# A change to a kernel

A Trainium2 kernel in raw Bass. Each change is traced through the code before it is run; then its result is given, and at the end why.

## The inputs

From the reference program:

~~~python
kernel_name = 'mk_cond_resid_d1_seqx_r2_324d77'
_drawn_inputs = setup_inputs
def setup_inputs(seed: int=0):
    np.random.seed(seed)
    _w = jnp.asarray
    def _rec_inputs():
        import jax
        import jax.numpy as jnp
        _rk = jax.random.key(seed)
        x = 7.22e-05 + 1 * jax.random.normal(jax.random.fold_in(_rk, 1), (16, 512, 1024), jnp.float32)
        _lenS = 512 - jax.random.randint(jax.random.fold_in(_rk, 7), (16,), 0, max(1, 512 // 4) + 1, jnp.int32)
        _lenS2 = 512 - jax.random.randint(jax.random.fold_in(_rk, 8), (16,), 0, max(1, 512 // 4) + 1, jnp.int32)
        cond_2048 = jax.random.bernoulli(jax.random.fold_in(_rk, 11), 0.5063, (16, 1024)).astype(jnp.float32)
        return (x, cond_2048)
    x, cond_2048 = _rec_inputs()
    def _L0_cond_setup():
        import jax, jax.numpy as jnp
        import numpy as np
        NH = 8
        NEG = -1e+30
        key = jax.random.key(seed)
        k1, k2, k3, k4 = jax.random.split(key, 4)
        B, D, T = (4, 512, 1024)
        x = jax.random.normal(k1, (B, D, T), dtype=jnp.float32)
        mask = jax.random.randint(k2, (B, T), 0, 2).astype(jnp.float32)
        lim = float(np.sqrt(6.0 / (D + D)))
        Wq = jax.random.uniform(k3, (D, D), dtype=jnp.float32, minval=-lim, maxval=lim)
        Wo = jax.random.uniform(k4, (D, D), dtype=jnp.float32, minval=-lim, maxval=lim)
        return {'x': x, 'mask': mask, 'Wq': Wq, 'Wo': Wo}
    _L0_cond_all = _L0_cond_setup()
    _L0_cond_in = {k: v for k, v in _L0_cond_all.items() if k in ('Wq', 'Wo')}
    del _L0_cond_all
    return {'x': x, 'cond_2048': cond_2048, 'L0_cond_Wq': _L0_cond_in['Wq'], 'L0_cond_Wo': _L0_cond_in['Wo']}
def setup_inputs(seed=0):
    import zlib
    import numpy as np
    out = dict(_drawn_inputs(seed))
    spreads = {}
    factors = {}
    for name, (base, spread) in spreads.items():
        noise = np.random.default_rng([zlib.crc32(name.encode()), seed]).standard_normal(out[name].shape)
        drawn = base * np.exp(spread * noise) if base else spread * noise
        out[name] = jnp.asarray(drawn.astype(out[name].dtype))
    for name, factor in factors.items():
        out[name] = (out[name] * factor).astype(out[name].dtype)
    return out
~~~

## The kernel

This version passes the check below. Parts that the changes do not touch are left out, as marked.

~~~python
from contextlib import ExitStack
import concourse.bass as bass
from concourse import mybir
P = 128
F32 = mybir.dt.float32
F32R = mybir.dt.float32r
BF16 = mybir.dt.bfloat16
F16 = mybir.dt.float16
I32 = mybir.dt.int32
ALU = mybir.AluOpType
ACT = mybir.ActivationFunctionType
AX = mybir.AxisListType
HEADS = 8
DK = 64
PAIRS = HEADS // 2
NEG = -1e30
SLOTS = 4
OPA, OPB, OPY, OPX = range(4)
class Form:
    def __init__(self, name, NT, R, T, NP, NA, NC, keeps_q):
        self.name, self.NT, self.R, self.T = name, NT, R, T
        self.C = NT * R
        self.H = self.C // 2
        self.NTALL = -(-T // R)
        self.RL = T - R * (self.NTALL - 1)
        self.NTAIL = self.NTALL - NT
        self.NP, self.NA, self.NC = NP, NA, NC
        self.late_scale = NT < 6
        self.keeps_q = keeps_q
    def rows(self, k):
        return self.RL if k == self.NTALL - 1 else self.R
def misc_jobs(form, has_prev, has_next):
    NT = form.NT
    table = {(h, k): [] for h in range(HEADS) for k in range(NT)}
    for h in range(HEADS):
        if h % 2 == 1 and (h < 7 or has_next):
            table[h, 0].append(("V", ((h + 1) // 2, 0)))
            table[h, 1].append(("V", ((h + 1) // 2, 1)))
        if h > 0 or has_prev:
            table[h, 2].append(("L", h - 1))
    for at, pair in (((0, 3), (2, 1)), ((1, 3), (3, 0)), ((2, 3), (3, 1)), ((4, 1), (4, 0)), ((4, 3), (4, 1)),
                     ((5, 3), (5, 0)), ((6, 3), (5, 1)), ((7, 3), (6, 0))):
        if at < (4, 0) or has_next:
            table[at].append(("proj", pair))
    if has_prev:
        for k, at in enumerate(out_steps(form)):
            table[at].append(("out", k))
    if has_next:
        for k in range(NT):
            table[3, k].append(("xT", k))
        table[6, 0].append(("xbar", 0))
        table[6, 1].append(("w", 0))
    for h in range(HEADS - 1 + has_next):
# ... lines 54 to 57 left out
TWO_PARTS = ("proj", "out", "w")
LATE = ("proj", "out", "w", "mT")
def out_steps(form):
    return [(1, 1), (1, 3), (1, 4), (2, 0), (2, 2)] if form.NT == 5 else \
        [(0, 5), (0, 5), (0, 6), (0, 6), (0, 7), (0, 7), (1, 1), (1, 3)]
def pool_jobs(form, has_prev, has_next):
    NT, NTAIL = form.NT, form.NTAIL
    table = {(h, k): [] for h in range(HEADS) for k in range(NT)}
    steps = list(table)
    scatters = [steps[steps.index(at) + 2] for at in out_steps(form)]
    gathers = [max(steps[steps.index(at) + 2], (1, 4)) for at in scatters]
    if has_prev:
        for i, at in enumerate(scatters):
# ... lines 71 to 83 left out
def vector_jobs(form, has_prev, has_next):
    table = {(h, k, a): [] for h in range(HEADS) for k in range(form.NT) for a in range(2)}
    for h in range(HEADS):
        if h > 0 or has_prev:
            for quarter, at in enumerate([(2, 1), (3, 0), (3, 1), (4, 0)]):
                table[(h, *at)].append(("reciprocal", quarter))
            table[h, 4, 1].append(("scale", 0))
            if not form.late_scale:
                table[h, 4, 1].append(("scale", 1))
        if form.late_scale and (h > 1 or has_prev):
            table[h, 0, 0].append(("scale", 1))
    if has_next:
        table[2, 3, 1].append(("masks", 0))
        table[2, 4, 1].append(("zero_masked", 0))
        steps = [(h, *at) for h in (4, 5) for at in ((0, 1), (1, 0), (1, 1), (2, 0), (3, 0))]
        for i in range(1, form.NTALL):
            table[steps[i - 1]].append(("sum_tokens", i))
# ... lines 101 to 105 left out
def tail_jobs(form):
    return [("L", -1, 0)] + [("out", k, 0) for k in range(form.NT)]
# ... lines 108 to 110 left out
        for i, (name, arg, back) in enumerate(jobs):
# ... lines 112 to 115 left out
        steps = list(table)
# ... lines 117 to 126 left out
    at = len(front)
# ... lines 128 to 131 left out
    last, end = give_table(tables[2], at, one_later(end))
    tail, _ = give(tail_jobs(form), at + count(tables[2]), one_later(end))
    return front, first, mid, last, tail
def at_least(eng, sem, value):
    if not isinstance(value, int) or value > 0:
        eng.wait_ge(sem, value)
# ... lines 138 to 141 left out
def attention_kernel(nc, x_rows, mask_t, wq, wqT, woT, out_rows, B, T, D):
    KD = D // P
    TT = T // P
    forms = [Form("small", 5, 108, T, 4, 2, 2, True), Form("middle", 5, 116, T, 4, 2, 2, True), Form("full", 8, 128, T, 2, 1, 1, False)]
    SCALE = float(DK) ** -0.5
    with ExitStack() as ctx:
        def sb(name, shape, dt, stack=ctx):
            return stack.enter_context(nc.sbuf_tensor(name, shape, dt))
        def psum(name, shape, dt):
            return ctx.enter_context(nc.psum_tensor(name, shape, dt))
        def sem(name):
            return ctx.enter_context(nc.semaphore(name))
        ST = [psum(f"scores{i}", [P, 512], F32) for i in range(3)]
        MX = [psum(f"max_scores{i}", [P, 512], F32) for i in range(2)]
        CT = psum("ctx_psum", [P, 512], F32)
        MB = [psum(f"misc{i}", [P, 512], F32) for i in range(2)]
        wqT_sb = sb("wqT_sb", [P, KD, D], F32)
        woT_sb = sb("woT_sb", [P, KD, D], F32)
        G = sb("G", [P, KD, D], F32)
        ident = sb("ident", [P, P], F32)
        identR = sb("identR", [P, P], F32R)
# ... lines 163 to 178 left out
        l_ready, out_ready = sem("l_ready"), sem("out_ready")
        exp_done, xT_kept, hi_done, v_kept = sem("exp_done"), sem("xT_kept"), sem("hi_done"), sem("v_kept")
        xbar_kept, w_kept, ct_kept, q_kept = sem("xbar_kept"), sem("w_kept"), sem("ct_kept"), sem("q_kept")
        mx_red, mcol_done, mrow_done, lo_done = sem("mx_red"), sem("mcol_done"), sem("mrow_done"), sem("lo_done")
        ctx_done, xv_done, xsum_step, mask_step = sem("ctx_done"), sem("xv_done"), sem("xsum_step"), sem("mask_step")
        out_step, out_done, rsum_done = sem("out_step"), sem("out_done"), sem("rsum_done")
        recip_step = sem("recip_step")
        pacc_step, idx_copied, tail_added = sem("pacc_step"), sem("idx_copied"), sem("tail_added")
        sp_passed, pool_passed = sem("sp_passed"), sem("pool_passed")
        dup = [sem(f"dup{i}") for i in range(SLOTS)]
# ... lines 189 to 203 left out
        for f, t in zip(forms, tensors):
            own = ExitStack()
            def keep(name, shape, dt, stack=own, t=t, f=f):
                t[name] = sb(f"{f.name}_{name}", shape, dt, stack)
            keep("xg", [P, 2, f.NTALL, D], F32)
            keep("xcT", [P, KD, f.C], F32)
            keep("idx", [P, B, f.NTALL], I32)
            keep("jidx", [P, f.NTALL], F32)
            keep("idx_cur", [P, 2, f.NTALL], I32)
# ... lines 213 to 229 left out
            keep("ops", [P, SLOTS, 4, f.C], F32R)
            keep("H", [P, 2, f.C], F32R)
            keep("L", [P, 2, f.C], F32R)
            if f.keeps_q:
                keep("Q", [P, 2, f.C], F32)
            keep("V", [P, 2, f.NT, P], F32)
            keep("Pt", [P, f.NP, 2, f.H], F32)
# ... lines 237 to 243 left out
            keep("mxp", [P, 2, f.NT, 2], F32)
            keep("mcol", [P, 2, f.NT], F32)
            keep("mrow", [f.NT, 2, f.R], F32R)
            if f is forms[-1]:
                over = ExitStack()
                wq_sb = sb("wq_sb", [P, KD, D], F32, over)
                over.close()
            keep("ctxT", [P, f.NC, KD, f.C], F32)
            own.close()
        block = ctx.enter_context(nc.Block())
        plans = [with_banks(f) for f in forms]
        def run_batches(eng, form, plan, batch, tail):
            front, first, mid, last, tail_plan = plan
            batch(0, 0, first, False, True)
            batch(1, 1, mid, True, True)
            with eng.Fori(2, B - 2, 2) as b:
                batch(b, 0, mid, True, True)
                batch(b + 1, 1, mid, True, True)
            batch(B - 2, 0, mid, True, True)
            batch(B - 1, 1, last, True, False)
            tail(tail_plan)
        def fitting_form(eng, body):
            eng.wait_ge(pos_done, 2)
            n = eng.value_load(n_max_i[0:1, 0:1], min_val=0, max_val=T)
            with eng.If(n <= forms[0].C):
                body(forms[0], tensors[0], plans[0])
            with eng.Else():
                with eng.If(n <= forms[1].C):
                    body(forms[1], tensors[1], plans[1])
                with eng.Else():
                    body(forms[2], tensors[2], plans[2])
        @block.sync
        def _(sp):
# ... lines 277 to 279 left out
            def body(f, t, plan):
                NT, R = f.NT, f.R
# ... lines 282 to 300 left out
                def batch(b, par, table, has_prev, has_next):
                    for h in range(HEADS):
                        s = HEADS * b + h
                        if h < HEADS - 1 or has_next:
                            put_max_row(s + 1, h + 1)
                        if h < HEADS - 3 or has_next:
                            copy_operands(s + 3, h + 3)
# ... lines 308 to 310 left out
        def _(pool):
# ... lines 312 to 323 left out
            def body(f, t, plan):
                NT, R, NTALL, NTAIL = f.NT, f.R, f.NTALL, f.NTAIL
# ... lines 326 to 362 left out
                def job(name, arg, b, par):
                    if name == "scatter":
                        wait_alone(pool, out_done, NT * (b - 1) + arg + 1, pool_passed)
                        scatter(1 - par, arg, scattered[arg])
                    elif name == "gather":
                        if arg <= NT:
                            copy_order(b + 1, 1 - par, arg)
                        gather(b + 1, 1 - par, arg)
                    elif name == "add_w":
                        add_w(b + 1, 1 - par, arg)
                    elif name == "scatter_tail":
                        scatter_tail(b + 1, 1 - par, arg)
                    elif name == "add_w_first":
                        add_w(b, par, arg)
                    elif name == "scatter_tail_first":
                        scatter_tail(b, par, arg)
# ... lines 379 to 392 left out
                    if k < NT:
                        copy_order(0, 0, k)
                    gather(0, 0, k)
                pool.wait_ge(idx_made, 2)
                nc.gpsimd.memset(t["ops"][DK:P, :, OPX, :].bitcast(F32), 0.0).then_inc(ops_cleared, 1)
                nc.gpsimd.memset(t["ops"][DK:P, :, OPY, :].bitcast(F32), 0.0).then_inc(ops_cleared, 1)
                pool.wait_ge(ops_cleared, 2)
                nc.gpsimd.memset(t["ops"][DK:DK + 1, :, OPY, :].bitcast(F32), 1.0).then_inc(ops_cleared, 1)
                def batch(b, par, table, has_prev, has_next):
                    jobs = pool_jobs(f, has_prev, has_next)
                    for h in range(HEADS):
                        for k in range(NT):
                            if k > 0:
                                add_tile(HEADS * b + h, h, k)
                            for name, arg in jobs[h, k]:
                                job(name, arg, b, par)
                def tail(jobs):
                    for i in range(NT):
                        pool.wait_ge(out_done, NT * (B - 1) + i + 1)
                        scatter((B - 1) % 2, i, scattered[i])
                    for i in range(NT):
                        pool.wait_ge(scattered[i], 16 * B)
                    for par in range(2):
                        at_least(pool, scattered_tail[par], 8 * NTAIL * B)
                run_batches(pool, f, plan, batch, tail)
            fitting_form(pool, body)
        @block.scalar
        def _(act):
            act.wait_ge(consts_made, 8)
            for k in range(KD):
                act.wait_ge(g_made, k + 1)
                nc.scalar.copy(G[:, k, :], MB[k % 2][:, 0:D]).then_inc(g_kept, 1)
            def body(f, t, plan):
                NT, R, C, H = f.NT, f.R, f.C, f.H
                def job(name, arg, bank, b, par):
                    if name == "xT":
                        act.wait_ge(xT_ready, NT * (b + 1) + arg + 1)
                        at_least(act, proj_ready, 2 * PAIRS * (b + 1))
# ... lines 431 to 441 left out
                    elif name == "proj":
# ... lines 443 to 448 left out
                        at_least(act, v_ready, 2 * p - 2)
                        cols = slice(half * H, half * H + H)
                        q = MB[bank][:, 0:H]
                        if f.keeps_q:
                            nc.scalar.copy(t["Q"][:, g % 2, cols], q).then_inc(q_kept, 1)
                            act.wait_ge(q_kept, 2 * p + half + 1)
                            q = t["Q"][:, g % 2, cols]
# ... lines 456 to 464 left out
                def keep_sums(s, bank):
                    act.wait_ge(l_ready, s + 1)
                    at_least(act, ctx_done, s)
                    nc.scalar.activation(t["rsum"][:], MB[bank][:, 0:H], ACT.Identity,
                                         bias=tiny[:, 0:1]).then_inc(rsum_done, 1)
                def keep_ctx(s, h):
                    act.wait_ge(pv_done, NT * (s + 1))
                    at_least(act, ctx_done, s)
                    nc.scalar.copy(t["ctxraw"][:], CT[:, 0:H]).then_inc(ct_kept, 1)
                for name, arg, bank, before in plan[0]:
                    job(name, arg, bank, 0 if name in ("proj", "V") else -1, 1)
                def batch(b, par, table, has_prev, has_next):
                    for h in range(HEADS):
                        s = HEADS * b + h
                        for k in range(NT):
                            if k == 1 and (h > 0 or has_prev):
                                keep_ctx(s - 1, h - 1)
                            n = NT * s + k
                            if h == 0 and k == 0:
                                act.wait_ge(mask_step, 3 * (b + 1))
                            at_least(act, pv_done, n - f.NP + 1)
                            ko, so = k - f.NP, s
                            while ko < 0:
                                ko, so = ko + NT, so - 1
                            at_least(act, pacc_step, (NT - 1) * so + max(ko, 1))
                            for half in range(2):
                                act.wait_ge(s_ready, 2 * n + half + 1)
                                nc.scalar.activation(t["Pt"][:R, (NT * h + k) % f.NP, half, :],
                                                     ST[(2 * (NT * h + k) + half) % 3][:R, 0:H], ACT.Exp,
                                                     bias=t["kbias"][:R, par, k:k + 1],
                                                     scale=SCALE).then_inc(exp_done, 1)
                            for name, arg, bank, before in table[h, k]:
                                if name == "L":
                                    keep_sums(s - 1, bank)
                                else:
                                    job(name, arg, bank, b, par)
                def tail(jobs):
                    keep_ctx(HEADS * B - 1, HEADS - 1)
                    keep_sums(HEADS * B - 1, jobs[0][2])
                run_batches(act, f, plan, batch, tail)
            fitting_form(act, body)
        @block.vector
        def _(dve):
# ... lines 508 to 530 left out
            def body(f, t, plan):
                NT, R, C, H, NTALL = f.NT, f.R, f.C, f.H, f.NTALL
# ... lines 533 to 594 left out
                def reduce_max(s, h, m):
                    dve.wait_ge(mx_ready, 2 * NT * s + m + 1)
                    nc.vector.tensor_reduce(t["mxp"][:R, h % 2, m // 2, m % 2:m % 2 + 1], MX[m % 2][:R, 0:H], AX.X,
                                            ALU.max).then_inc(mx_red, 1)
                    if m == 2 * NT - 1:
                        dve.wait_ge(mx_red, 2 * NT * (s + 1))
                        at_least(dve, mT_ready, s - 1)
                        nc.vector.tensor_reduce(t["mcol"][:R, h % 2, :], t["mxp"][:R, h % 2], AX.X, ALU.max,
                                                negate=True).then_inc(mcol_done, 1)
                def job(name, arg, bank, b, par, s):
                    if name == "mT":
                        h = arg
                        dve.wait_ge(mT_ready, s + 1)
                        at_least(dve, mrow_put[h % 2], 16 * ((HEADS // 2) * b + h // 2))
                        nc.vector.tensor_copy(t["mrow"][:, h % 2, :], MB[bank][:NT, 0:R]).then_inc(mrow_done, 1)
                    elif name == "proj":
                        g, half = arg
                        p = PAIRS * b + g
                        dve.wait_ge(hi_done, 2 * p + half + 1)
                        cols = slice(half * H, half * H + H)
                        q = t["Q"][:, g % 2, cols] if f.keeps_q else MB[bank][:, 0:H]
                        nc.vector.tensor_tensor(t["L"][:, g % 2, cols], q,
                                                t["H"][:, g % 2, cols].bitcast(F32), ALU.subtract).then_inc(lo_done, 1)
                    elif name == "out":
                        finish_tile(b - 1, 1 - par, arg, bank)
                    elif name == "xT":
                        if arg + 1 < NT:
                            zero_masked(b + 1, 1 - par, arg + 1)
                def reciprocal(s, quarter):
                    dve.wait_ge(rsum_done, s + 1)
                    cols = slice(H * quarter // 4, H * (quarter + 1) // 4)
                    nc.vector.reciprocal(t["rsum"][:, cols], t["rsum"][:, cols]).then_inc(recip_step, 1)
                def scale(s, h, b, par, half):
                    if half == 0:
                        dve.wait_ge(recip_step, 4 * (s + 1))
                        dve.wait_ge(ct_kept, s + 1)
                        if h == 0:
                            at_least(dve, out_ready, NT * (b - f.NC + 1))
                    r0, pr = DK * half, DK * (h % 2)
                    last = nc.vector.tensor_tensor(
                        t["ctxT"][pr:pr + DK, par % f.NC, h // 2, half * H:half * H + H],
                        t["rsum"][r0:r0 + DK, :], t["ctxraw"][r0:r0 + DK, :], ALU.mult)
                    if half == 1:
                        last.then_inc(ctx_done, 1)
                def alone(name, arg, b, par, h):
                    if name == "reciprocal":
                        reciprocal(HEADS * b + h, arg)
                    elif name == "scale":
                        if h < 0:
                            scale(HEADS * b + h, HEADS + h, b - 1, 1 - par, arg)
                        else:
                            scale(HEADS * b + h, h, b, par, arg)
                    elif name == "masks":
                        masks(b + 1, 1 - par)
                    elif name == "zero_masked":
                        zero_masked(b + 1, 1 - par, arg)
                    elif name == "sum_tokens":
                        sum_tokens(b + 1, 1 - par, arg)
# ... lines 653 to 670 left out
                for name, arg, bank, before in plan[0]:
                    if name == "mT":
                        for m in range(2 * NT):
                            reduce_max(0, 0, m)
                    job(name, arg, bank, -1 if name == "xT" else 0, 1 if name == "xT" else 0, 0)
                    if name == "mT":
                        for m in range(2 * NT):
                            reduce_max(1, 1, m)
                    if name == "proj" and arg[0] < 2:
# ... lines 680 to 682 left out
                def batch(b, par, table, has_prev, has_next):
                    extras = vector_jobs(f, has_prev, has_next)
                    late = []
                    for h in range(HEADS):
                        s = HEADS * b + h
                        for k in range(NT):
                            for a in range(2):
                                if h < HEADS - 2 or has_next:
                                    reduce_max(s + 2, h + 2, 2 * k + a)
                                due = [j for j in table[h, k] if j[0] not in LATE] if a == 1 else late
                                for name, arg, bank, before in due:
                                    job(name, arg, bank, b, par, s + 1 if name == "mT" else s - 1)
                                if a == 1:
                                    late = [j for j in table[h, k] if j[0] in LATE]
                                for name, arg in extras[h, k, a]:
                                    alone(name, arg, b, par, h - 1 if k > 0 else h - 2)
                    assert not late
                def tail(jobs):
                    if f.late_scale:
                        alone("scale", 1, B, B % 2, -2)
                    for name, arg, bank, before in jobs:
                        job(name, arg, bank, B, B % 2, HEADS * B - 1)
                        if name == "L":
                            for quarter in range(4):
                                alone("reciprocal", quarter, B, B % 2, -1)
                            for half in range(2):
                                alone("scale", half, B, B % 2, -1)
                run_batches(dve, f, plan, batch, tail)
            fitting_form(dve, body)
        @block.tensor
        def _(pe):
# ... lines 714 to 722 left out
            def body(f, t, plan):
                NT, R, C, H, NTALL = f.NT, f.R, f.C, f.H, f.NTALL
# ... lines 725 to 744 left out
                def tile_cols(i):
                    return slice(R * i, R * i + R)
                def half_cols(i):
                    return slice(H * i, H * i + H)
                def max_scores(s, s4, h, m):
                    ops = t["ops"][:, h % SLOTS]
                    if m == 0:
                        pe.wait_ge(dup[h % SLOTS], 96 * (s4 + 1))
# ... lines 753 to 780 left out
                    last.then_inc(pv_done, 1)
                def bank_left(name, arg, b):
                    if name == "xT":
                        at_least(pe, xT_kept, NT * (b + 1) + arg + 1)
                    elif name == "xbar":
                        at_least(pe, xbar_kept, b + 2)
                    elif name == "w":
                        at_least(pe, w_kept, b + 2)
                    elif name == "proj":
                        at_least(pe, q_kept if f.keeps_q else lo_done, 2 * (PAIRS * b + arg[0]) + arg[1] + 1)
                    elif name == "V":
                        at_least(pe, v_kept, 2 * (PAIRS * b + arg[0]) + arg[1] + 1)
                    elif name == "mT":
                        at_least(pe, mrow_done, HEADS * b + arg + 1)
                    elif name == "L":
                        at_least(pe, rsum_done, HEADS * b + arg + 1)
                    elif name == "out":
                        at_least(pe, out_step, NT * (b - 1) + arg + 1)
                def job(name, arg, bank, before, b, par, s, chunks=range(KD)):
                    mb = MB[bank]
                    if before and chunks[0] == 0:
                        bank_left(before[0], before[1], b + before[2])
# ... lines 803 to 822 left out
                    elif name == "proj":
                        g, half = arg
                        if chunks[0] == 0:
                            pe.wait_ge(xT_kept, NT * (b + g // PAIRS + 1))
                        for c in chunks:
                            last = nc.tensor.matmul(mb[:, 0:H], wqT_sb[:, c, P * (g % PAIRS):P * (g % PAIRS) + P],
                                                    t["xcT"][:, c, half_cols(half)], start=(c == 0), stop=(c == KD - 1))
                        if c == KD - 1:
                            last.then_inc(proj_ready, 1)
                    elif name == "V":
                        g, part = arg
                        pe.wait_ge(q_kept if f.keeps_q else lo_done, 2 * (PAIRS * b + g) + 2)
                        for i in range(min(4, NT - 4 * part)):
                            cols = tile_cols(4 * part + i)
                            if f.keeps_q:
                                last = nc.tensor.transpose(mb[:R, P * i:P * i + P], t["Q"][:, g % 2, cols], ident[:])
                                continue
                            nc.tensor.matmul(mb[:R, P * i:P * i + P], t["H"][:, g % 2, cols], identR[:],
# ... lines 841 to 852 left out
                        last.then_inc(l_ready, 1)
                    elif name == "out":
                        if chunks[0] == 0:
                            pe.wait_ge(ctx_done, HEADS * b)
                        for c in chunks:
                            last = nc.tensor.matmul(mb[:R, 0:D], t["ctxT"][:, (1 - par) % f.NC, c, tile_cols(arg)],
                                                    woT_sb[:, c, :], start=(c == 0), stop=(c == KD - 1))
                        if c == KD - 1:
                            last.then_inc(out_ready, 1)
                for (name, arg, bank, before), (_, _, b) in zip(plan[0], front_jobs(f)):
                    if before:
                        bank_left(*before)
                    if name == "mT":
# ... lines 866 to 878 left out
                def batch(b, par, table, has_prev, has_next):
                    for h in range(HEADS):
                        s = HEADS * b + h
                        for k in range(NT):
                            ahead = h < HEADS - 2 or has_next
                            if ahead:
                                max_scores(s + 2, 2 * b + (h + 2) // SLOTS, h + 2, 2 * k)
                            scores(s, (HEADS // 2) * b + h // 2, h, k)
                            misc(table[h, k], b, par, s, 0)
                            if ahead:
                                max_scores(s + 2, 2 * b + (h + 2) // SLOTS, h + 2, 2 * k + 1)
                            if k > 0:
                                times_values(s, PAIRS * b + h // 2, h, k - 1)
                            elif h > 0:
                                times_values(s - 1, PAIRS * b + (h - 1) // 2, h - 1, NT - 1)
                            elif has_prev:
                                times_values(s - 1, PAIRS * b - 1, HEADS - 1, NT - 1)
                            misc(table[h, k], b, par, s, 1)
                def tail(jobs):
                    times_values(HEADS * B - 1, PAIRS * B - 1, HEADS - 1, NT - 1)
                    for name, arg, bank, before in jobs:
                        job(name, arg, bank, before, B, B % 2, HEADS * B - 1)
                run_batches(pe, f, plan, batch, tail)
            fitting_form(pe, body)
def kernel(x, cond_2048, L0_cond_Wq, L0_cond_Wo):
# ... lines 904 to 907 left out
    B, D, T = x.shape
# ... lines 909 to 918 left out
    ins = [nc.dram_tensor(n, a.shape, F32, kind="ExternalInput").ap() for n, a in arrays.items()]
    out = nc.dram_tensor("out_rows", (B * T, D), F32, kind="ExternalOutput").ap()
# ... lines 921 to 924 left out
~~~

## The check

Each version is built for the chip and then run in the instruction-level simulator with its race detector on. The run must end, and the outputs must be finite and agree with the reference within bounds. A version can fail by a data race, a semaphore race, a deadlock, NaN or inf, wrong values, a read of memory that it has not written, or a refusal by the build. The simulator fills memory that was never written with NaN and refuses most reads of bytes that still belong to an earlier tile. The race detector takes semaphore waits and drains, with what follows from them, as order. Queue order serves between TensorE's matmuls and transposes, except in the row-tile case below; on another engine it does not order a compute instruction's write after an earlier compute instruction's read, whatever the distance. It also counts as data races, when nothing orders them, two engines on one PSUM bank and 32-partition quadrant, reads included; two matmuls from different row tiles of one tiling mode into one bank and quadrant; and two Pool instructions in which different Q7 cores both read or both write the same 16 partitions, the cores being counted from each operand's start partition. A wait on an engine's compute instruction covers its earlier compute instructions. Most reads of SBUF or PSUM bytes last written under another tensor's name are refused, padding included.

## Change 1, to the kernel above

~~~diff
--- before.py
+++ after.py
@@ -17,28 +17,28 @@
 SLOTS = 4
 OPA, OPB, OPY, OPX = range(4)
 class Form:
-    def __init__(self, name, NT, R, T, NP, NA, NC, keeps_q):
+    def __init__(self, name, NT, R, T, NP, NA, split):
         self.name, self.NT, self.R, self.T = name, NT, R, T
         self.C = NT * R
         self.H = self.C // 2
         self.NTALL = -(-T // R)
         self.RL = T - R * (self.NTALL - 1)
         self.NTAIL = self.NTALL - NT
-        self.NP, self.NA, self.NC = NP, NA, NC
-        self.late_scale = NT < 6
-        self.keeps_q = keeps_q
+        self.NP, self.NA = NP, NA
+        self.split = split
     def rows(self, k):
         return self.RL if k == self.NTALL - 1 else self.R
 def misc_jobs(form, has_prev, has_next):
     NT = form.NT
     table = {(h, k): [] for h in range(HEADS) for k in range(NT)}
+    steps = list(table)
     for h in range(HEADS):
         if h % 2 == 1 and (h < 7 or has_next):
             table[h, 0].append(("V", ((h + 1) // 2, 0)))
             table[h, 1].append(("V", ((h + 1) // 2, 1)))
         if h > 0 or has_prev:
             table[h, 2].append(("L", h - 1))
-    for at, pair in (((0, 3), (2, 1)), ((1, 3), (3, 0)), ((2, 3), (3, 1)), ((4, 1), (4, 0)), ((4, 3), (4, 1)),
+    for at, pair in (((0, 3), (2, 1)), ((1, 3), (3, 0)), ((2, 3), (3, 1)), ((4, 2), (4, 0)), ((4, 3), (4, 1)),
                      ((5, 3), (5, 0)), ((6, 3), (5, 1)), ((7, 3), (6, 0))):
         if at < (4, 0) or has_next:
             table[at].append(("proj", pair))
@@ -47,7 +47,7 @@
             table[at].append(("out", k))
     if has_next:
         for k in range(NT):
-            table[3, k].append(("xT", k))
+            table[steps[3 * NT + k + (1 if form.split else 0)]].append(("xT", k))
         table[6, 0].append(("xbar", 0))
         table[6, 1].append(("w", 0))
     for h in range(HEADS - 1 + has_next):
@@ -58,13 +58,13 @@
 TWO_PARTS = ("proj", "out", "w")
 LATE = ("proj", "out", "w", "mT")
 def out_steps(form):
-    return [(1, 1), (1, 3), (1, 4), (2, 0), (2, 2)] if form.NT == 5 else \
+    return [(1, 2), (1, 4), (2, 0), (2, 2), (2, 4)] if form.NT == 5 else \
         [(0, 5), (0, 5), (0, 6), (0, 6), (0, 7), (0, 7), (1, 1), (1, 3)]
 def pool_jobs(form, has_prev, has_next):
     NT, NTAIL = form.NT, form.NTAIL
     table = {(h, k): [] for h in range(HEADS) for k in range(NT)}
     steps = list(table)
-    scatters = [steps[steps.index(at) + 2] for at in out_steps(form)]
+    scatters = [steps[steps.index(at) + (1 if form.split else 2)] for at in out_steps(form)]
     gathers = [max(steps[steps.index(at) + 2], (1, 4)) for at in scatters]
     if has_prev:
         for i, at in enumerate(scatters):
@@ -88,13 +88,14 @@
             for quarter, at in enumerate([(2, 1), (3, 0), (3, 1), (4, 0)]):
                 table[(h, *at)].append(("reciprocal", quarter))
             table[h, 4, 1].append(("scale", 0))
-            if not form.late_scale:
+            if not form.split:
                 table[h, 4, 1].append(("scale", 1))
-        if form.late_scale and (h > 1 or has_prev):
+        if form.split and (h > 1 or has_prev):
             table[h, 0, 0].append(("scale", 1))
+            table[h, 1, 1].append(("ctx_low", 0))
     if has_next:
-        table[2, 3, 1].append(("masks", 0))
-        table[2, 4, 1].append(("zero_masked", 0))
+        table[(3, 0, 0) if form.split else (2, 3, 1)].append(("masks", 0))
+        table[(3, 0, 1) if form.split else (2, 4, 1)].append(("zero_masked", 0))
         steps = [(h, *at) for h in (4, 5) for at in ((0, 1), (1, 0), (1, 1), (2, 0), (3, 0))]
         for i in range(1, form.NTALL):
             table[steps[i - 1]].append(("sum_tokens", i))
@@ -142,7 +143,8 @@
 def attention_kernel(nc, x_rows, mask_t, wq, wqT, woT, out_rows, B, T, D):
     KD = D // P
     TT = T // P
-    forms = [Form("small", 5, 108, T, 4, 2, 2, True), Form("middle", 5, 116, T, 4, 2, 2, True), Form("full", 8, 128, T, 2, 1, 1, False)]
+    forms = [Form("small", 5, 108, T, 4, 2, True), Form("middle", 5, 116, T, 4, 2, True),
+             Form("full", 8, 128, T, 2, 1, False)]
     SCALE = float(DK) ** -0.5
     with ExitStack() as ctx:
         def sb(name, shape, dt, stack=ctx):
@@ -155,8 +157,6 @@
         MX = [psum(f"max_scores{i}", [P, 512], F32) for i in range(2)]
         CT = psum("ctx_psum", [P, 512], F32)
         MB = [psum(f"misc{i}", [P, 512], F32) for i in range(2)]
-        wqT_sb = sb("wqT_sb", [P, KD, D], F32)
-        woT_sb = sb("woT_sb", [P, KD, D], F32)
         G = sb("G", [P, KD, D], F32)
         ident = sb("ident", [P, P], F32)
         identR = sb("identR", [P, P], F32R)
@@ -179,10 +179,12 @@
         l_ready, out_ready = sem("l_ready"), sem("out_ready")
         exp_done, xT_kept, hi_done, v_kept = sem("exp_done"), sem("xT_kept"), sem("hi_done"), sem("v_kept")
         xbar_kept, w_kept, ct_kept, q_kept = sem("xbar_kept"), sem("w_kept"), sem("ct_kept"), sem("q_kept")
+        whi_done, ctx_hi_done = sem("whi_done"), sem("ctx_hi_done")
         mx_red, mcol_done, mrow_done, lo_done = sem("mx_red"), sem("mcol_done"), sem("mrow_done"), sem("lo_done")
         ctx_done, xv_done, xsum_step, mask_step = sem("ctx_done"), sem("xv_done"), sem("xsum_step"), sem("mask_step")
         out_step, out_done, rsum_done = sem("out_step"), sem("out_done"), sem("rsum_done")
-        recip_step = sem("recip_step")
+        recip_step, xlo_done, ctx_lo_done = sem("recip_step"), sem("xlo_done"), sem("ctx_lo_done")
+        wlo_done = sem("wlo_done")
         pacc_step, idx_copied, tail_added = sem("pacc_step"), sem("idx_copied"), sem("tail_added")
         sp_passed, pool_passed = sem("sp_passed"), sem("pool_passed")
         dup = [sem(f"dup{i}") for i in range(SLOTS)]
@@ -206,7 +208,7 @@
             def keep(name, shape, dt, stack=own, t=t, f=f):
                 t[name] = sb(f"{f.name}_{name}", shape, dt, stack)
             keep("xg", [P, 2, f.NTALL, D], F32)
-            keep("xcT", [P, KD, f.C], F32)
+            keep("xcT", [P, KD, f.C], F32R if f.split else F32)
             keep("idx", [P, B, f.NTALL], I32)
             keep("jidx", [P, f.NTALL], F32)
             keep("idx_cur", [P, 2, f.NTALL], I32)
@@ -230,7 +232,7 @@
             keep("ops", [P, SLOTS, 4, f.C], F32R)
             keep("H", [P, 2, f.C], F32R)
             keep("L", [P, 2, f.C], F32R)
-            if f.keeps_q:
+            if f.split:
                 keep("Q", [P, 2, f.C], F32)
             keep("V", [P, 2, f.NT, P], F32)
             keep("Pt", [P, f.NP, 2, f.H], F32)
@@ -244,11 +246,21 @@
             keep("mxp", [P, 2, f.NT, 2], F32)
             keep("mcol", [P, 2, f.NT], F32)
             keep("mrow", [f.NT, 2, f.R], F32R)
-            if f is forms[-1]:
+            if f.split:
+                for name in ("wqT_hi", "wqT_lo", "woT_hi", "woT_lo"):
+                    keep(name, [P, KD, D], F32R)
+                keep("xcT_lo", [P, KD, f.C], F32R)
+                keep("ctx", [P, f.C], F32)
+                keep("ctxT", [P, KD + 1, f.C], F32R)
+                keep("ctxT_lo", [P, KD + 1, f.C], F32R)
+            else:
                 over = ExitStack()
+                sb("under_wq", [P, KD, f.C - D], F32, over)
                 wq_sb = sb("wq_sb", [P, KD, D], F32, over)
                 over.close()
-            keep("ctxT", [P, f.NC, KD, f.C], F32)
+                keep("ctxT", [P, KD, f.C], F32)
+                wqT_sb = sb("wqT_sb", [P, KD, D], F32, own)
+                woT_sb = sb("woT_sb", [P, KD, D], F32, own)
             own.close()
         block = ctx.enter_context(nc.Block())
         plans = [with_banks(f) for f in forms]
@@ -262,6 +274,8 @@
             batch(B - 2, 0, mid, True, True)
             batch(B - 1, 1, last, True, False)
             tail(tail_plan)
+        def ctx_chunk(f, pair, par):
+            return KD if f.split and pair == 0 and par == 1 else pair
         def fitting_form(eng, body):
             eng.wait_ge(pos_done, 2)
             n = eng.value_load(n_max_i[0:1, 0:1], min_val=0, max_val=T)
@@ -393,7 +407,14 @@
                     if k < NT:
                         copy_order(0, 0, k)
                     gather(0, 0, k)
+                if f.split:
+                    for i, (w, name) in enumerate(((wqT_sb, "wqT"), (woT_sb, "woT"))):
+                        pool.wait_ge(whi_done, i + 1)
+                        nc.gpsimd.tensor_tensor(t[name + "_lo"][:], w[:], t[name + "_hi"][:].bitcast(F32),
+                                                ALU.subtract).then_inc(wlo_done, 1)
                 pool.wait_ge(idx_made, 2)
+                if f.split:
+                    pool.wait_ge(wlo_done, 2)
                 nc.gpsimd.memset(t["ops"][DK:P, :, OPX, :].bitcast(F32), 0.0).then_inc(ops_cleared, 1)
                 nc.gpsimd.memset(t["ops"][DK:P, :, OPY, :].bitcast(F32), 0.0).then_inc(ops_cleared, 1)
                 pool.wait_ge(ops_cleared, 2)
@@ -419,11 +440,15 @@
         @block.scalar
         def _(act):
             act.wait_ge(consts_made, 8)
-            for k in range(KD):
-                act.wait_ge(g_made, k + 1)
-                nc.scalar.copy(G[:, k, :], MB[k % 2][:, 0:D]).then_inc(g_kept, 1)
             def body(f, t, plan):
                 NT, R, C, H = f.NT, f.R, f.C, f.H
+                if f.split:
+                    act.wait_ge(loaded, 48)
+                    nc.scalar.copy(t["wqT_hi"][:], wqT_sb[:]).then_inc(whi_done, 1)
+                    nc.scalar.copy(t["woT_hi"][:], woT_sb[:]).then_inc(whi_done, 1)
+                for k in range(KD):
+                    act.wait_ge(g_made, k + 1)
+                    nc.scalar.copy(G[:, k, :], MB[k % 2][:, 0:D]).then_inc(g_kept, 1)
                 def job(name, arg, bank, b, par):
                     if name == "xT":
                         act.wait_ge(xT_ready, NT * (b + 1) + arg + 1)
@@ -449,7 +474,7 @@
                         at_least(act, v_ready, 2 * p - 2)
                         cols = slice(half * H, half * H + H)
                         q = MB[bank][:, 0:H]
-                        if f.keeps_q:
+                        if f.split:
                             nc.scalar.copy(t["Q"][:, g % 2, cols], q).then_inc(q_kept, 1)
                             act.wait_ge(q_kept, 2 * p + half + 1)
                             q = t["Q"][:, g % 2, cols]
@@ -471,6 +496,12 @@
                     act.wait_ge(pv_done, NT * (s + 1))
                     at_least(act, ctx_done, s)
                     nc.scalar.copy(t["ctxraw"][:], CT[:, 0:H]).then_inc(ct_kept, 1)
+                def ctx_high(s, h, b, par):
+                    act.wait_ge(ctx_done, s + 1)
+                    at_least(act, out_ready, NT * (b - 1 if h < 2 else b))
+                    pr = DK * (h % 2)
+                    nc.scalar.copy(t["ctxT"][pr:pr + DK, ctx_chunk(f, h // 2, par), :],
+                                   t["ctx"][pr:pr + DK, :]).then_inc(ctx_hi_done, 1)
                 for name, arg, bank, before in plan[0]:
                     job(name, arg, bank, 0 if name in ("proj", "V") else -1, 1)
                 def batch(b, par, table, has_prev, has_next):
@@ -498,9 +529,16 @@
                                     keep_sums(s - 1, bank)
                                 else:
                                     job(name, arg, bank, b, par)
+                            if f.split and k == 0 and h > 1:
+                                ctx_high(s - 2, h - 2, b, par)
+                            elif f.split and k == 0 and has_prev:
+                                ctx_high(s - 2, HEADS + h - 2, b - 1, 1 - par)
                 def tail(jobs):
                     keep_ctx(HEADS * B - 1, HEADS - 1)
                     keep_sums(HEADS * B - 1, jobs[0][2])
+                    if f.split:
+                        ctx_high(HEADS * B - 2, HEADS - 2, B - 1, (B - 1) % 2)
+                        ctx_high(HEADS * B - 1, HEADS - 1, B - 1, (B - 1) % 2)
                 run_batches(act, f, plan, batch, tail)
             fitting_form(act, body)
         @block.vector
@@ -612,7 +650,7 @@
                         p = PAIRS * b + g
                         dve.wait_ge(hi_done, 2 * p + half + 1)
                         cols = slice(half * H, half * H + H)
-                        q = t["Q"][:, g % 2, cols] if f.keeps_q else MB[bank][:, 0:H]
+                        q = t["Q"][:, g % 2, cols] if f.split else MB[bank][:, 0:H]
                         nc.vector.tensor_tensor(t["L"][:, g % 2, cols], q,
                                                 t["H"][:, g % 2, cols].bitcast(F32), ALU.subtract).then_inc(lo_done, 1)
                     elif name == "out":
@@ -620,19 +658,33 @@
                     elif name == "xT":
                         if arg + 1 < NT:
                             zero_masked(b + 1, 1 - par, arg + 1)
+                    elif name == "xT_lo" and f.split:
+                        dve.wait_ge(xT_kept, NT * (b + 1) + arg + 1)
+                        cols = slice(R * arg, R * arg + R)
+                        nc.vector.tensor_tensor(t["xcT_lo"][:, :, cols],
+                                                MB[bank][:, 0:KD * R].rearrange("p (c r) -> p c r", c=KD),
+                                                t["xcT"][:, :, cols].bitcast(F32), ALU.subtract).then_inc(xlo_done, 1)
                 def reciprocal(s, quarter):
                     dve.wait_ge(rsum_done, s + 1)
                     cols = slice(H * quarter // 4, H * (quarter + 1) // 4)
                     nc.vector.reciprocal(t["rsum"][:, cols], t["rsum"][:, cols]).then_inc(recip_step, 1)
+                def ctx_low(s, h, par):
+                    dve.wait_ge(ctx_hi_done, s + 1)
+                    pr, c = DK * (h % 2), ctx_chunk(f, h // 2, par)
+                    nc.vector.tensor_tensor(t["ctxT_lo"][pr:pr + DK, c, :], t["ctx"][pr:pr + DK, :],
+                                            t["ctxT"][pr:pr + DK, c, :].bitcast(F32),
+                                            ALU.subtract).then_inc(ctx_lo_done, 1)
                 def scale(s, h, b, par, half):
                     if half == 0:
                         dve.wait_ge(recip_step, 4 * (s + 1))
                         dve.wait_ge(ct_kept, s + 1)
-                        if h == 0:
-                            at_least(dve, out_ready, NT * (b - f.NC + 1))
-                    r0, pr = DK * half, DK * (h % 2)
+                        if f.split:
+                            at_least(dve, ctx_lo_done, s - 1)
+                        elif h == 0:
+                            at_least(dve, out_ready, NT * b)
+                    r0, pr, cols = DK * half, DK * (h % 2), slice(half * H, half * H + H)
                     last = nc.vector.tensor_tensor(
-                        t["ctxT"][pr:pr + DK, par % f.NC, h // 2, half * H:half * H + H],
+                        t["ctx"][pr:pr + DK, cols] if f.split else t["ctxT"][pr:pr + DK, h // 2, cols],
                         t["rsum"][r0:r0 + DK, :], t["ctxraw"][r0:r0 + DK, :], ALU.mult)
                     if half == 1:
                         last.then_inc(ctx_done, 1)
@@ -644,6 +696,8 @@
                             scale(HEADS * b + h, HEADS + h, b - 1, 1 - par, arg)
                         else:
                             scale(HEADS * b + h, h, b, par, arg)
+                    elif name == "ctx_low":
+                        ctx_low(HEADS * b + h, h % HEADS, par if h >= 0 else 1 - par)
                     elif name == "masks":
                         masks(b + 1, 1 - par)
                     elif name == "zero_masked":
@@ -673,6 +727,8 @@
                         for m in range(2 * NT):
                             reduce_max(0, 0, m)
                     job(name, arg, bank, -1 if name == "xT" else 0, 1 if name == "xT" else 0, 0)
+                    if name == "xT":
+                        job("xT_lo", arg, bank, -1, 1, 0)
                     if name == "mT":
                         for m in range(2 * NT):
                             reduce_max(1, 1, m)
@@ -693,13 +749,15 @@
                                 for name, arg, bank, before in due:
                                     job(name, arg, bank, b, par, s + 1 if name == "mT" else s - 1)
                                 if a == 1:
-                                    late = [j for j in table[h, k] if j[0] in LATE]
+                                    late = [("xT_lo" if j[0] == "xT" else j[0], *j[1:]) for j in table[h, k]
+                                            if j[0] in LATE or j[0] == "xT"]
                                 for name, arg in extras[h, k, a]:
                                     alone(name, arg, b, par, h - 1 if k > 0 else h - 2)
                     assert not late
                 def tail(jobs):
-                    if f.late_scale:
+                    if f.split:
                         alone("scale", 1, B, B % 2, -2)
+                        alone("ctx_low", 0, B, B % 2, -2)
                     for name, arg, bank, before in jobs:
                         job(name, arg, bank, B, B % 2, HEADS * B - 1)
                         if name == "L":
@@ -707,6 +765,8 @@
                                 alone("reciprocal", quarter, B, B % 2, -1)
                             for half in range(2):
                                 alone("scale", half, B, B % 2, -1)
+                            if f.split:
+                                alone("ctx_low", 0, B, B % 2, -1)
                 run_batches(dve, f, plan, batch, tail)
             fitting_form(dve, body)
         @block.tensor
@@ -746,6 +806,8 @@
                     return slice(R * i, R * i + R)
                 def half_cols(i):
                     return slice(H * i, H * i + H)
+                def pair_cols(i):
+                    return slice(P * i, P * i + P)
                 def max_scores(s, s4, h, m):
                     ops = t["ops"][:, h % SLOTS]
                     if m == 0:
@@ -781,13 +843,13 @@
                     last.then_inc(pv_done, 1)
                 def bank_left(name, arg, b):
                     if name == "xT":
-                        at_least(pe, xT_kept, NT * (b + 1) + arg + 1)
+                        at_least(pe, xlo_done if f.split else xT_kept, NT * (b + 1) + arg + 1)
                     elif name == "xbar":
                         at_least(pe, xbar_kept, b + 2)
                     elif name == "w":
                         at_least(pe, w_kept, b + 2)
                     elif name == "proj":
-                        at_least(pe, q_kept if f.keeps_q else lo_done, 2 * (PAIRS * b + arg[0]) + arg[1] + 1)
+                        at_least(pe, q_kept if f.split else lo_done, 2 * (PAIRS * b + arg[0]) + arg[1] + 1)
                     elif name == "V":
                         at_least(pe, v_kept, 2 * (PAIRS * b + arg[0]) + arg[1] + 1)
                     elif name == "mT":
@@ -796,6 +858,16 @@
                         at_least(pe, rsum_done, HEADS * b + arg + 1)
                     elif name == "out":
                         at_least(pe, out_step, NT * (b - 1) + arg + 1)
+                def product(out, left, left_whole, left_at, right, right_whole, right_at, c):
+                    if not f.split:
+                        return nc.tensor.matmul(out, left_whole[left_at], right_whole[right_at],
+                                                start=(c == 0), stop=(c == KD - 1))
+                    lefts = [t[n] for n in ((left + "_hi", left + "_lo") if left == "wqT" else (left, left + "_lo"))]
+                    rights = [t[n] for n in ((right + "_hi", right + "_lo") if right == "woT" else (right, right + "_lo"))]
+                    for i, (a, z) in enumerate(((0, 0), (0, 1), (1, 0))):
+                        last = nc.tensor.matmul(out, lefts[a][left_at], rights[z][right_at],
+                                                start=(c == 0 and i == 0), stop=(c == KD - 1 and i == 2))
+                    return last
                 def job(name, arg, bank, before, b, par, s, chunks=range(KD)):
                     mb = MB[bank]
                     if before and chunks[0] == 0:
@@ -823,18 +895,18 @@
                     elif name == "proj":
                         g, half = arg
                         if chunks[0] == 0:
-                            pe.wait_ge(xT_kept, NT * (b + g // PAIRS + 1))
+                            pe.wait_ge(xlo_done if f.split else xT_kept, NT * (b + g // PAIRS + 1))
                         for c in chunks:
-                            last = nc.tensor.matmul(mb[:, 0:H], wqT_sb[:, c, P * (g % PAIRS):P * (g % PAIRS) + P],
-                                                    t["xcT"][:, c, half_cols(half)], start=(c == 0), stop=(c == KD - 1))
+                            last = product(mb[:, 0:H], "wqT", wqT_sb, (slice(None), c, pair_cols(g % PAIRS)),
+                                           "xcT", t["xcT"], (slice(None), c, half_cols(half)), c)
                         if c == KD - 1:
                             last.then_inc(proj_ready, 1)
                     elif name == "V":
                         g, part = arg
-                        pe.wait_ge(q_kept if f.keeps_q else lo_done, 2 * (PAIRS * b + g) + 2)
+                        pe.wait_ge(q_kept if f.split else lo_done, 2 * (PAIRS * b + g) + 2)
                         for i in range(min(4, NT - 4 * part)):
                             cols = tile_cols(4 * part + i)
-                            if f.keeps_q:
+                            if f.split:
                                 last = nc.tensor.transpose(mb[:R, P * i:P * i + P], t["Q"][:, g % 2, cols], ident[:])
                                 continue
                             nc.tensor.matmul(mb[:R, P * i:P * i + P], t["H"][:, g % 2, cols], identR[:],
@@ -853,12 +925,15 @@
                         last.then_inc(l_ready, 1)
                     elif name == "out":
                         if chunks[0] == 0:
-                            pe.wait_ge(ctx_done, HEADS * b)
+                            pe.wait_ge(ctx_lo_done if f.split else ctx_done, HEADS * b)
                         for c in chunks:
-                            last = nc.tensor.matmul(mb[:R, 0:D], t["ctxT"][:, (1 - par) % f.NC, c, tile_cols(arg)],
-                                                    woT_sb[:, c, :], start=(c == 0), stop=(c == KD - 1))
+                            last = product(mb[:R, 0:D], "ctxT", t["ctxT"],
+                                           (slice(None), ctx_chunk(f, c, 1 - par), tile_cols(arg)),
+                                           "woT", woT_sb, (slice(None), c, slice(None)), c)
                         if c == KD - 1:
                             last.then_inc(out_ready, 1)
+                if f.split:
+                    pe.wait_ge(wlo_done, 2)
                 for (name, arg, bank, before), (_, _, b) in zip(plan[0], front_jobs(f)):
                     if before:
                         bank_left(*before)
~~~

### Trace

1. Hunks in order.
   - `Form`: `NC`, `late_scale` and `keeps_q` become `split`, true for small and middle.
   - `misc_jobs`: xT jobs shift one step for split forms, and proj (4,0) moves to (4,2). `out_steps` and the scatter offset also change.
   - `vector_jobs`: adds `table[h, 1, 1].append(("ctx_low", 0))`, and moves masks and zero_masked.
   - Buffers: `wqT_sb` and `woT_sb` move from the shared area into the full form's stack. Split forms gain `wqT_hi/lo`, `woT_hi/lo`, `xcT_lo`, `ctx`, `ctxT` and `ctxT_lo` (KD+1 chunks). `under_wq` pads `wq_sb`.
   - Semaphores: `whi_done`, `ctx_hi_done`, `xlo_done`, `ctx_lo_done`, `wlo_done`.
   - Pool: two subtracts for the weight low parts.
   - ACT: two hi copies, the G copies moved into `body`, and `ctx_high`.
   - DVE: `xT_lo`, `ctx_low`, and `scale` writing `ctx`.
   - PE: `product` with three matmuls per chunk, and waits on `xlo_done`, `ctx_lo_done` and `wlo_done`.

2. Which form runs? The mask is Bernoulli(0.5063) over 1024, with mean about 518 and deviation 16. The maximum over 16 rows is near 546. The limits are 540, 580 and 1024, so small or middle runs, both `split=True`. The added code is therefore exercised.

3. Space, and overlap of weights with their new parts. Printed bytes per partition, leaving out the unseen keeps:
   - Full: 32768 + 16384 + 608 + 65536 + 32768 + 1216 + 16384 (`ctxT`) + 16384 (weights) = 182048. The 16384 moved out of the shared area, so the full total is as before.
   - Middle: 36864 + 9280 + 684 + 37120 + 13920 + 5120 + 9280 + 1048 = 113316. Then 32768 of weight parts reach 146084, `xcT_lo` 155364, `ctx` 157684, and the two ctxT buffers 180884.
   - The full form's `wq_sb` starts at 149280 + 8192 = 157472, with `wqT_sb` at 165664 and `woT_sb` at 173856.

   On printed sizes, the hi and lo weight parts end at 146084, below all three loaded weights. `ctxT` overlaps loaded weights, but its first write waits on `ctx_done`, which follows PE work after `pe.wait_ge(wlo_done, 2)`. The unseen keeps are not guessed at.

4. Startup. ACT waits `loaded` 48 and copies the hi parts, then Pool subtracts under `whi_done` i+1, giving `wlo_done` 2. The Pool subtract works from partition 0 and the following memsets start at partition 64, so different Q7 cores write the same partitions. The Trainium skill's GPSIMD page says consecutive Pool instructions are no barrier between cores. `pool.wait_ge(wlo_done, 2)` closes this. All subtract operands are in SBUF, which GpSimd may access. The G copies now follow the `pos_done` wait; whether PE's prologue feeds `pos_done` after G lies in left-out lines.

5. xT and its low part. `xT_lo` waits `xT_kept`, reads the misc bank and increments `xlo_done`; the next user of the bank waits `xlo_done`. Could PE and DVE block each other? xT 4 is issued at (4,0), and its `xT_lo` is late, at DVE (4,1,0), after `reduce_max` m=2. PE issues that `max_scores` before `misc` at (4,1), and proj (4,0) comes at (4,2). The order goes forward. Overwriting of `xcT_lo` is covered because ACT's xT copy waits `proj_ready` 2·PAIRS·(b+1).

6. Which head does each new DVE job handle? The call is `alone(name, arg, b, par, h - 1 if k > 0 else h - 2)`. In `extras` the key is (h, k, a).
   - `scale` half 0 sits at (h,4,1): k=4, so it handles head h−1.
   - `scale` half 1 sits at (h,0,0): k=0, so it handles head h−2.
   - `ctx_low` sits at (h,1,1): k=1, so it handles head h−1.

   `ctx_low(HEADS * b + h, ...)` uses the passed head unchanged.

7. First trip, batch 0. The guard `h > 1 or has_prev` puts the first entries at h=2. At (2,0,0), `scale` half 1 of head 0 raises `ctx_done` to 1. At (2,1,1), `ctx_low` is called with head 1, so s=1, and it issues `dve.wait_ge(ctx_hi_done, 2)`.

8. Who raises `ctx_hi_done` to 2? ACT at (2,0) runs `ctx_high(s - 2, ...)` for head 0, which waits `ctx_done` 1 and gives `ctx_hi_done` 1. The next is at ACT (3,0) for head 1, with `act.wait_ge(ctx_done, s + 1)` = 2.

   `ctx_done` is raised only by `if half == 1: last.then_inc(ctx_done, 1)`. Head 1's half 0 is at DVE (2,4,1) and its half 1 at (3,0,0). Both come after the wait at (2,1,1) in DVE program order.

9. Could head 1's half 1 be issued earlier? The early entry at (h,4,1) is under `if not form.split`, and the other `scale` calls are in the tail. A front call could exist only in DVE lines left out; but `ctx_high` for head 1 is printed at ACT (3,0), behind exps of heads 2 and 3. Those need PE scores, whose progress needs DVE's `reduce_max`, and DVE is parked. The printed lines give no other increment of `ctx_hi_done`. So DVE waits on ACT, ACT on `ctx_done`, and `ctx_done` on DVE.

10. A check on the intended count. The tail calls `alone("ctx_low", 0, B, B % 2, -2)`, head 6 of the last batch, then −1 for head 7. The last batch at h=7 would already name head 6, so head 6 would occur twice and head 0 of batch 0 never. The tail agrees with the lag of two in `ctx_high`; the entry at k=1 does not. The disagreement is real, not a misreading of the index.

11. Remaining places. `scale` waits `ctx_lo_done` s−1, which covers the reader two heads earlier on the same `ctx` rows. The extra `ctxT` chunk alternates pair 0 by parity, and `ctx_high` waits `out_ready` NT·(b−1) for h<2, NT·b otherwise. These would hold if reached. `product` starts only at c=0, i=0 and stops at c=KD−1, i=2.

12. The wait in step 7 is on every schedule and in the first batch. No earlier certain fault was found in the printed lines. The forecast is a hang: DVE at `ctx_hi_done` ≥ 2, whose increment depends on DVE's own later `scale`.

Verdict before the run: it deadlocks (chance of passing: 3 in 100).

### Result

The version deadlocked.

~~~text
DeadlockException: Deadlock detected!
simulate(): machine quiescent with 32 timeline(s) still parked — deadlock:
  core 0 I-134: parked on SemWait { wait: SyncWait { sync_type: semaphore, id: 140, ant_name: Some("mrow_done"), wait_mode: sem_ge_imm, wait_value: Some(5), wait_reg: None }, receive_overhead_ns: 0 }
  core 0 I-21023: parked on SemWait { wait: SyncWait { sync_type: semaphore, id: 137, ant_name: Some("ctx_hi_done"), wait_mode: sem_ge_imm, wait_value: Some(2), wait_reg: None }, receive_overhead_ns: 7 }
  core 0 I-2346: parked on SemWait { wait: SyncWait { sync_type: semaphore, id: 128, ant_name: Some("exp_done"), wait_mode: sem_ge_imm, wait_value: Some(28), wait_reg: None }, receive_overhead_ns: 35 }
[cut]
~~~

## Trying a fix

Steps 6 to 10 found it: `I-21023` is parked on `ctx_hi_done` at 2, head 1's count, because the `k > 0` rule sends `ctx_low` head h−1. Only its lag must become two. `mrow_done` 5 and `exp_done` 28 likely follow from the parked DVE. The tail is already right.

~~~diff
--- before.py
+++ after.py
@@ -753,5 +753,5 @@
                                             if j[0] in LATE or j[0] == "xT"]
                                 for name, arg in extras[h, k, a]:
-                                    alone(name, arg, b, par, h - 1 if k > 0 else h - 2)
+                                    alone(name, arg, b, par, h - 1 if k > 0 and name != "ctx_low" else h - 2)
                     assert not late
                 def tail(jobs):
~~~

At (2,1,1) DVE now waits for `ctx_hi_done` 1, which ACT raises at (2,0) after `scale` at (2,0,0). Head 7 is reached at (1,1,1), ahead of the output product at (1,2), and the tail adds heads 6 and 7 once each. No buffer or count total changes. The remaining risk is a fault hidden until now, in bank reuse around the moved xT jobs or in the left-out buffers that share the weights' space. Chance of passing: 85 in 100.

The patched version passed the check.

The run confirms that the lag of two heads for `ctx_low` breaks the cycle and that the added split arithmetic stays within bounds for these inputs; the patched version was not run on a chip. The patch cures the fault, adds no wait and gives up no part of the change. Only `ctx_low` changes its head; `scale` and the reciprocals keep theirs, and the tail needs no mending. The full form did not run.

## Why change 1 failed

The rule that decides it comes from the code: a wait cannot be met by an increment that needs a later instruction of the waiting queue. Before the change the dispatcher's split at k = 0 fitted each printed job, since only `scale` half 1 lagged by two heads, and `ctx_low` did not exist. A chip would hang too; the Trainium skill's page on debugging hangs lists an unsatisfiable set of semaphore waits as a cause.

The trace in hindsight. The forecast was right. Steps 6 to 9 decided it, and they hold; step 10 rightly read the tail as the intended lag.

Step 3 left unseen buffers open, step 4 the prologue order of the `G` copies, and step 9 a possible front call. The parked wait settles step 9. The patched version differs in one line only, so for the form that ran the check also clears the layout, the `G` order, the `xT_lo` handover and the `ctxT` reuse.

To carry over. When a job is added to a schedule table whose dispatcher derives the head from the step, evaluate that expression at the new step, then check that the semaphore count the job waits for can be reached without a later instruction of its own queue.
